# A change to a kernel

A Trainium2 kernel in raw Bass. Each change is traced through the code before it is run; then its result is given, and at the end why.

## The inputs

The reference program's inputs, by name, type and shape:

~~~text
x: float32 [8, 100, 256]
ctx_2048: float32 [8, 1444, 256]
mask_1xSxS2_ff0: float32 [1, 100, 1444]
g_xattn: float32 [2]
g_ffn: float32 [2]
L0_xattn_Wq: float32 [256, 2048]
L0_xattn_bq: float32 [2048]
L0_xattn_Wk: float32 [256, 512]
L0_xattn_bk: float32 [512]
L0_xattn_Wv: float32 [256, 512]
L0_xattn_bv: float32 [512]
L0_xattn_Wo: float32 [2048, 256]
L0_xattn_qn_w: float32 [128]
L0_xattn_kn_w: float32 [128]
L0_ffn_gate_weight: float32 [8, 256]
L0_ffn_wi: float32 [8, 256, 1024]
L0_ffn_wo: float32 [8, 1024, 256]
L1_xattn_Wq: float32 [256, 256]
L1_xattn_bq: float32 [256]
L1_xattn_Wkv: float32 [256, 512]
L1_xattn_bkv: float32 [512]
L1_xattn_Wp: float32 [256, 256]
L1_xattn_bp: float32 [256]
L1_ffn_Wr: float32 [8, 256]
L1_ffn_Wg: float32 [8, 176, 256]
L1_ffn_Wu: float32 [8, 176, 256]
L1_ffn_Wd: float32 [8, 256, 176]
L1_ffn_Wsg: float32 [352, 256]
L1_ffn_Wsu: float32 [352, 256]
L1_ffn_Wsd: float32 [256, 352]
~~~

## The kernel

This version passes the check below. Parts that the changes do not touch are left out, as marked.

~~~python
from contextlib import ExitStack
import numpy as np
import concourse.bass as bass
from concourse import mybir
F32 = mybir.dt.float32
BF16 = mybir.dt.bfloat16
I16 = mybir.dt.int16
I32 = mybir.dt.int32
ALU = mybir.AluOpType
ACT = mybir.ActivationFunctionType
AX = mybir.AxisListType
P = 128
BANK = 512
B = 8
S = 100
T = B * S
NT = -(-T // P)
TR = T - (NT - 1) * P
SE = 1444
D = 256
DC = D // P
# ... lines 22 to 25 left out
class Space:
# ... lines 27 to 33 left out
    def sb(self, name, shape, dt=F32):
        return self.ctx.enter_context(self.nc.sbuf_tensor(f"{self.stage}_{name}", shape, dt))
    def ps(self, name, shape, dt=F32):
        return self.ctx.enter_context(self.nc.psum_tensor(f"{self.stage}_{name}", shape, dt))
# ... lines 38 to 68 left out
def layer_norm(nc, stage, ident, x_src, add_src, gate, x_dst, xnT, xrow=None):
    with ExitStack() as ctx:
# ... lines 71 to 79 left out
        dve_own, sqrted, normed, turned, evac, stored, var_ready = (
            sp.sem(n) for n in ("dve_own", "sqrted", "normed", "turned", "evac", "stored", "var_ready"))
# ... lines 82 to 85 left out
        def _(sp_):
# ... lines 87 to 94 left out
            if x_dst is not None:
                d_full, d_rest = token_tiles(x_dst)
                sp_.wait_ge(summed, 1)
                sp_.dma_start(d_full, x[:, 0:NT - 1, :]).then_inc(stored, 16)
                sp_.dma_start(d_rest, x[0:TR, NT - 1, :]).then_inc(stored, 16)
                sp_.wait_ge(stored, 32)
        @block.scalar
        def _(act):
# ... lines 103 to 105 left out
            if xnT is not None:
# ... lines 107 to 109 left out
        def _(dve):
# ... lines 111 to 117 left out
            if add is not None:
                dve.wait_ge(tanhed, 1)
                dve.scalar_tensor_tensor(out=x[:, :, :], in0=add[:, :, :], scalar=g[:, 1:2], in1=x[:, :, :],
                                         op0=ALU.mult, op1=ALU.add).then_inc(summed, 1)
                dve.wait_ge(summed, 1)
            if xnT is None:
                return
            own(dve.tensor_reduce(stat[:, 0, :], x[:, :, :], AX.X, ALU.add))
            own(dve.tensor_scalar(stat[:, 0, :], stat[:, 0, :], 1.0 / D, None, ALU.mult))
            if x_dst is not None:
                dve.wait_ge(stored, 32)
            own(dve.tensor_tensor(x[:, :, :], x[:, :, :], stat[:, 0, :].unsqueeze(2).to_broadcast([P, NT, D]), ALU.subtract))
            own(dve.tensor_tensor(sq[:, :, :], x[:, :, :], x[:, :, :], ALU.mult))
            own(dve.tensor_reduce(stat[:, 1, :], sq[:, :, :], AX.X, ALU.add))
            dve.tensor_scalar(stat[:, 1, :], stat[:, 1, :], 1.0 / D, LN_EPS, ALU.mult, ALU.add).then_inc(var_ready, 1)
            dve.wait_ge(sqrted, 1)
            own(dve.reciprocal(stat[:, 3, :], stat[:, 2, :]))
            dve.tensor_tensor(x[:, :, :], x[:, :, :], stat[:, 3, :].unsqueeze(2).to_broadcast([P, NT, D]),
                              ALU.mult).then_inc(normed, 1)
            for j in range(4):
                c, n0 = j // 2, 4 * (j % 2)
                w = min(4 * P, T - n0 * P)
                dve.wait_ge(turned, j + 1)
                dve.tensor_copy(xnT[:, c, n0 * P:n0 * P + w], xt[j][:, 0:w]).then_inc(evac, 1)
        @block.tensor
        def _(pe):
            if xnT is None:
                return
            pe.wait_ge(normed, 1)
            for j in range(4):
                c, n0 = j // 2, 4 * (j % 2)
                tiles = range(n0, min(n0 + 4, NT))
                for n in tiles:
                    rows = P if n < NT - 1 else TR
                    at = (n - n0) * P
                    mm = pe.transpose(xt[j][:, at:at + rows], x[0:rows, n, c * P:(c + 1) * P],
                                      ident[0:rows, 0:rows])
                mm.then_inc(turned, 1)
NH, NKV, HD = 16, 4, 128
KC = -(-SE // P)
KR = SE - (KC - 1) * P
SOFT = float(HD) ** -0.5
def attention0(nc, ident, xnT, ctxT, mask, Wq, bq, Wk, bk, Wv, bv, Wo, qn_w, kn_w, out):
    G = NH // NKV
    parts = [(n * BANK, min(BANK, SE - n * BANK)) for n in range(-(-SE // BANK))]
    NP = len(parts)
    NJ = 8
    NSQ = KC * NKV + NH
    TG = 4
    NG = KC // TG
    rows_of = lambda c: P if c < KC - 1 else KR
    with ExitStack() as ctx:
        sp = Space(nc, ctx, "a0")
        wq = sp.sb("wq", [P, DC, NH * HD])
        wk = sp.sb("wk", [P, DC, NKV * HD])
        wv = sp.sb("wv", [P, DC, NKV * HD])
        wo = sp.sb("wo", [P, NH, D])
        bk_all = sp.sb("bk", [P, NKV * HD])
        bv_all = sp.sb("bv", [P, NKV * HD])
        bq_all = sp.sb("bq", [S, NH, HD])
        qn_col = sp.sb("qn", [P, 2])
        kn_col = sp.sb("kn", [P, 1])
        maskt = sp.sb("mask", [S, SE])
        xb = sp.sb("xb", [P, DC, S])
        cx = sp.sb("ctx", [P, DC, SE])
        krow = sp.sb("krow", [P, KC, NKV * HD])
        KT = sp.sb("KT", [P, NKV, SE])
        V = sp.sb("V", [P, KC, NKV * HD])
        QO = sp.sb("QO", [P, NH, S])
        orow = sp.sb("orow", [S, NH, HD])
        prob = sp.sb("prob", [S, 2, SE])
        PT = sp.sb("PT", [P, NG, TG * S])
        kstat = sp.sb("kstat", [P, 4, KC * NKV])
        qstat = sp.sb("qstat", [S, 4, NH])
        soft = sp.sb("soft", [S, 4, NH])
        junk = sp.sb("junk", [P, NJ, HD])
        ores = sp.sb("ores", [S, D])
        psum = sp.ps("banks", [P, 8, BANK])
        flat = psum[:, :, :].rearrange("p b n -> p (b n)")
        bank = [psum[:, i, :] for i in range(8)]
        SB = [bank[0:3], bank[3:6]]
        score_of = [flat[0:S, 0:SE], flat[0:S, 3 * BANK:3 * BANK + SE]]
        BPT, BO = bank[6], bank[7]
        names = ("weights", "ctx_in", "x_in", "kv_ready", "kv_evac", "ctx_used", "x_used", "squared", "k_var",
                 "k_sd", "k_rs", "k_norm", "kt_ready", "kt_evac", "q_ready", "q_evac", "q_var", "q_sd",
                 "q_rs", "q_norm", "qt_ready", "qt_evac", "s_ready", "max_found", "max_done", "sum_turned", "exp_done", "pt_ready", "pt_evac",
                 "pv_done", "o_evac", "ot_ready", "ot_evac", "wo_ready", "wo_evac", "stored", "set_up", "own")
        (weights, ctx_in, x_in, kv_ready, kv_evac, ctx_used, x_used, squared, k_var, k_sd, k_rs, k_norm, kt_ready,
         kt_evac, q_ready, q_evac, q_var, q_sd, q_rs, q_norm, qt_ready, qt_evac, s_ready, max_found, max_done, sum_turned,
         exp_done, pt_ready, pt_evac, pv_done, o_evac, ot_ready, ot_evac, wo_ready, wo_evac, stored, set_up,
         own_) = (sp.sem(n) for n in names)
        passed = sp.sem("passed")
        N_WEIGHTS = 16 * 10
        block = ctx.enter_context(nc.Block())
        @block.sync
        def _(sync):
            sync.dma_start(wk[:, :, :], Wk.rearrange("(c p) n -> p c n", p=P)).then_inc(weights, 16)
            sync.dma_start(wv[:, :, :], Wv.rearrange("(c p) n -> p c n", p=P)).then_inc(weights, 16)
            sync.dma_start(bk_all[:, :], bk.to_broadcast([P, NKV * HD])).then_inc(weights, 16)
            sync.dma_start(bv_all[:, :], bv.to_broadcast([P, NKV * HD])).then_inc(weights, 16)
            sync.dma_start(wq[:, :, :], Wq.rearrange("(c p) n -> p c n", p=P)).then_inc(weights, 16)
            sync.dma_start(bq_all[:, :, :].rearrange("p h d -> p (h d)"), bq.to_broadcast([S, NH * HD])).then_inc(weights, 16)
            sync.dma_start(qn_col[:, 0:1], qn_w).then_inc(weights, 16)
# ... lines 221 to 233 stand in the diff
            pe.wait_ge(weights, N_WEIGHTS)
            with pe.Fori(0, B) as b:
                pe.wait_ge(ctx_in, 16 * (b + 1))
                for c in range(KC):
                    n = rows_of(c)
                    for j, w in enumerate((wk, wv)):
                        if c < 3:
                            pe.wait_ge(wo_evac, b)
                        else:
                            pe.wait_ge(kv_evac, 2 * KC * b + 2 * (c - 3) + j + 1)
                        for k in range(DC):
                            mm = pe.matmul(SB[j][c % 3][0:n, :], cx[:, k, c * P:c * P + n], w[:, k, :],
                                           start=(k == 0), stop=(k == DC - 1))
                        mm.then_inc(kv_ready, 1)
                pe.nop().then_inc(ctx_used, 1)
                pe.wait_ge(x_in, 16 * (b + 1))
                pe.wait_ge(kv_evac, 2 * KC * (b + 1))
                for n in range(4):
                    for k in range(DC):
                        mm = pe.matmul(bank[n][0:S, :], xb[:, k, :], wq[:, k, n * BANK:(n + 1) * BANK],
                                       start=(k == 0), stop=(k == DC - 1))
                    mm.then_inc(q_ready, 1)
                pe.nop().then_inc(x_used, 1)
                for c in range(KC):
                    n = rows_of(c)
                    wait_apart(pe, k_norm, KC * b + c + 1, passed)
                    if c >= 2:
                        wait_apart(pe, kt_evac, KC * b + c - 1, passed)
                    for g in range(NKV):
                        mm = pe.transpose(bank[4 + c % 2][:, g * P:g * P + n], krow[0:n, c, g * HD:(g + 1) * HD],
                                          ident[0:n, 0:n])
                    mm.then_inc(kt_ready, 1)
                pe.wait_ge(q_norm, b + 1)
                for n in range(4):
                    for h in range(4):
                        mm = pe.transpose(bank[n][:, h * S:(h + 1) * S], orow[:, 4 * n + h, :], ident[0:S, 0:S])
                    mm.then_inc(qt_ready, 1)
                pe.wait_ge(qt_evac, 4 * (b + 1))
                pe.wait_ge(kt_evac, KC * (b + 1))
                def scores(h, n):
                    if n == 0 and h >= 2:
                        pe.wait_ge(max_done, NH * b + h - 1)
                    at, w = parts[n]
                    mm = pe.matmul(SB[h % 2][n][0:S, 0:w], QO[:, h, :], KT[:, h // G, at:at + w],
                                   start=True, stop=True)
                    if n == NP - 1:
                        mm.then_inc(s_ready, 1)
                def turn(h, g):
                    if g == 0:
                        pe.wait_ge(exp_done, NH * b + h + 1)
                    pe.wait_ge(pt_evac, NG * NH * b + NG * h + g)
                    for j in range(TG):
                        c = TG * g + j
                        n = rows_of(c)
                        mm = pe.transpose(BPT[0:n, j * S:(j + 1) * S], prob[:, h % 2, c * P:c * P + n],
                                          ident[0:S, 0:S])
                    mm.then_inc(pt_ready, 1)
                def weigh(h, g):
                    if g == 0:
                        pe.wait_ge(o_evac, NH * b + h)
                    pe.wait_ge(pt_evac, NG * NH * b + NG * h + g + 1)
                    for j in range(TG):
                        c = TG * g + j
                        n = rows_of(c)
                        mm = pe.matmul(BO[0:S, 0:HD], PT[0:n, g, j * S:(j + 1) * S],
                                       V[0:n, c, (h // G) * HD:(h // G + 1) * HD],
                                       start=(c == 0), stop=(c == KC - 1))
                    mm.then_inc(pv_done, 1)
                for h in range(2):
                    for n in range(NP):
                        scores(h, n)
                for h in range(NH):
                    turn(h, 0)
                    if h + 2 < NH:
                        scores(h + 2, 0)
                    turn(h, 1)
                    weigh(h, 0)
                    if h + 2 < NH:
                        scores(h + 2, 1)
                    turn(h, 2)
                    weigh(h, 1)
                    if h + 2 < NH:
                        scores(h + 2, 2)
                    weigh(h, 2)
                pe.wait_ge(o_evac, NH * (b + 1))
                for n in range(4):
                    for h in range(4):
                        mm = pe.transpose(bank[n][:, h * S:(h + 1) * S], orow[:, 4 * n + h, :], ident[0:S, 0:S])
                    mm.then_inc(ot_ready, 1)
                pe.wait_ge(ot_evac, 4 * (b + 1))
                for h in range(NH):
                    mm = pe.matmul(bank[4][0:S, 0:D], QO[:, h, :], wo[:, h, :], start=(h == 0), stop=(h == NH - 1))
                mm.then_inc(wo_ready, 1)
        @block.vector
        def _(dve):
            own0 = Chain(dve, own_)
            own0(dve.memset(kstat[:, :, :], 1.0))
            dve.wait_ge(weights, N_WEIGHTS)
            own0(dve.tensor_scalar(qn_col[:, 1:2], qn_col[:, 0:1], SOFT, None, ALU.mult))
            dve.nop().then_inc(set_up, 1)
            with dve.Fori(0, B) as b:
                if True:
                    for c in range(KC):
                        n = rows_of(c)
                        dve.wait_ge(kv_ready, 2 * KC * b + 2 * c + 1)
                        if c == 0:
                            dve.wait_ge(kt_ready, KC * b)
                        dve.tensor_tensor(krow[0:n, c, :], SB[0][c % 3][0:n, :], bk_all[0:n, :],
                                          ALU.add).then_inc(kv_evac, 1)
                        dve.wait_ge(kv_ready, 2 * KC * b + 2 * c + 2)
                        if c == 0:
                            dve.wait_ge(pv_done, NG * NH * b)
                        dve.tensor_tensor(V[0:n, c, :], SB[1][c % 3][0:n, :], bv_all[0:n, :],
                                          ALU.add).then_inc(kv_evac, 1)
                dve.wait_ge(squared, NSQ * b + KC * NKV)
                dve.tensor_scalar(kstat[:, 1, :], kstat[:, 0, :], 1.0 / HD, RMS_EPS, ALU.mult,
                                  ALU.add).then_inc(k_var, 1)
                dve.wait_ge(ot_ready, 4 * b)
                for n in range(4):
                    dve.wait_ge(q_ready, 4 * b + n + 1)
                    dve.tensor_tensor(orow[:, 4 * n:4 * n + 4, :],
                                      bank[n][0:S, :].rearrange("p (h d) -> p h d", h=4),
                                      bq_all[:, 4 * n:4 * n + 4, :], ALU.add).then_inc(q_evac, 1)
                dve.wait_ge(k_sd, b + 1)
                dve.reciprocal(kstat[:, 3, :], kstat[:, 2, :]).then_inc(k_rs, 1)
                dve.wait_ge(k_rs, b + 1)
                for c in range(KC):
                    n = rows_of(c)
                    for g in range(NKV):
                        i = dve.tensor_scalar(krow[0:n, c, g * HD:(g + 1) * HD], krow[0:n, c, g * HD:(g + 1) * HD],
                                              kstat[0:n, 3, c * NKV + g:c * NKV + g + 1], None, ALU.mult)
                    i.then_inc(k_norm, 1)
                dve.wait_ge(squared, NSQ * (b + 1))
                dve.tensor_scalar(qstat[:, 1, :], qstat[:, 0, :], 1.0 / HD, RMS_EPS, ALU.mult,
                                  ALU.add).then_inc(q_var, 1)
                dve.wait_ge(q_sd, b + 1)
                dve.reciprocal(qstat[:, 3, :], qstat[:, 2, :]).then_inc(q_rs, 1)
                dve.wait_ge(q_rs, b + 1)
                dve.tensor_tensor(orow[:, :, :], orow[:, :, :], qstat[:, 3, :].unsqueeze(2).to_broadcast([S, NH, HD]),
                                  ALU.mult).then_inc(q_norm, 1)
                def maximum(h):
                    wait_apart(dve, s_ready, NH * b + h + 1, passed)
                    if h >= 2:
                        wait_apart(dve, pt_ready, NG * NH * b + NG * (h - 1), passed)
                    dve.tensor_tensor_reduce(prob[:, h % 2, :], score_of[h % 2], maskt[:, :], 1.0, -HUGE,
                                             ALU.add, ALU.max, soft[:, 0, h:h + 1]).then_inc(max_found, 1)
                    dve.wait_ge(max_found, NH * b + h + 1)
                    dve.tensor_scalar(soft[:, 1, h:h + 1], soft[:, 0, h:h + 1], -1.0, None,
                                      ALU.mult).then_inc(max_done, 1)
                maximum(0)
                maximum(1)
                for h in range(NH):
# ... lines 386 to 399 stand in the diff
        @block.scalar
        def _(act):
            act.wait_ge(set_up, 1)
            with act.Fori(0, B) as b:
                for c in range(KC):
                    n = rows_of(c)
                    act.wait_ge(kv_evac, 2 * KC * b + 2 * c + 1)
                    for g in range(NKV):
                        m = c * NKV + g
                        if m >= NJ:
                            act.wait_ge(squared, NSQ * b + m - NJ + 1)
                        act.activation(junk[0:n, m % NJ, :], krow[0:n, c, g * HD:(g + 1) * HD], ACT.Square,
                                       accum_out=kstat[0:n, 0, m:m + 1]).then_inc(squared, 1)
                act.wait_ge(k_var, b + 1)
                act.activation(kstat[:, 2, :], kstat[:, 1, :], ACT.Sqrt).then_inc(k_sd, 1)
                for h in range(NH):
                    if h % 4 == 0:
                        act.wait_ge(q_evac, 4 * b + h // 4 + 1)
                    m = KC * NKV + h
                    act.wait_ge(squared, NSQ * b + m - NJ + 1)
                    act.activation(junk[0:S, m % NJ, :], orow[:, h, :], ACT.Square,
                                   accum_out=qstat[:, 0, h:h + 1]).then_inc(squared, 1)
                act.wait_ge(q_var, b + 1)
                act.activation(qstat[:, 2, :], qstat[:, 1, :], ACT.Sqrt).then_inc(q_sd, 1)
                for c in range(KC):
                    n = rows_of(c)
                    act.wait_ge(kt_ready, KC * b + c + 1)
                    act.activation(KT[:, :, c * P:c * P + n],
                                   bank[4 + c % 2].rearrange("p (g n) -> p g n", g=NKV)[:, :, 0:n],
                                   ACT.Copy, scale=kn_col[:, 0:1]).then_inc(kt_evac, 1)
                for n in range(4):
                    act.wait_ge(qt_ready, 4 * b + n + 1)
                    act.activation(QO[:, 4 * n:4 * n + 4, :].rearrange("p h s -> p (h s)"), bank[n][:, 0:4 * S],
                                   ACT.Copy, scale=qn_col[:, 1:2]).then_inc(qt_evac, 1)
                def exponential(h):
                    act.wait_ge(max_done, NH * b + h + 1)
                    act.activation(prob[:, h % 2, :], prob[:, h % 2, :], ACT.Exp, bias=soft[:, 1, h:h + 1],
                                   accum_out=soft[:, 2, h:h + 1]).then_inc(exp_done, 1)
                exponential(0)
                for h in range(NH):
                    for g in (0, 2):
                        act.wait_ge(pt_ready, NG * NH * b + NG * h + g + 1)
                        act.wait_ge(pv_done, NG * NH * b + max(NG * (h - 1) + g + 1, 0))
                        if g < NG - 1:
                            act.copy(PT[:, g, :], BPT[:, 0:TG * S]).then_inc(pt_evac, 1)
                            if h + 1 < NH:
                                exponential(h + 1)
                        else:
                            act.copy(PT[:, g, 0:(TG - 1) * S], BPT[:, 0:(TG - 1) * S])
                            act.copy(PT[0:KR, g, (TG - 1) * S:], BPT[0:KR, (TG - 1) * S:TG * S]).then_inc(pt_evac, 1)
                for n in range(4):
                    act.wait_ge(ot_ready, 4 * b + n + 1)
                    act.copy(QO[:, 4 * n:4 * n + 4, :].rearrange("p h s -> p (h s)"),
                             bank[n][:, 0:4 * S]).then_inc(ot_evac, 1)
E0, I0 = 8, 1024
CAP = int(np.floor(1.25 * T / E0))
CAP = max(CAP + CAP % 2, 4)
def route(sp, own, pe_logits, exped, logits, gate, small, top, E, index_weight):
    dve = own.eng
    G, work, prob_ = gate[:, 0], gate[:, 1], gate[:, 2]
    masks = [gate[:, 3 + i] for i in range(top)]
    wide = [P, NT, E]
    dve.wait_ge(pe_logits, 1)
    own(dve.tensor_copy(gate[:, 0, 0:NT - 1, :], logits[:, 0:NT - 1, :]))
    own(dve.tensor_copy(gate[0:TR, 0, NT - 1, :], logits[0:TR, NT - 1, :]))
    own(dve.tensor_reduce(small[:, 0, :], G, AX.X, ALU.max))
    own(dve.tensor_tensor(prob_, G, small[:, 0, :].unsqueeze(2).to_broadcast(wide), ALU.subtract))
    dve.nop().then_inc(exped[0], 1)
    for i in range(top):
        if i:
            own(dve.scalar_tensor_tensor(out=G, in0=masks[i - 1], scalar=-HUGE, in1=G, op0=ALU.mult, op1=ALU.add))
            own(dve.tensor_reduce(small[:, 0, :], G, AX.X, ALU.max))
        own(dve.tensor_tensor(work, G, small[:, 0, :].unsqueeze(2).to_broadcast(wide), ALU.is_equal))
        own(dve.tensor_tensor(work, work, index_weight, ALU.mult))
        own(dve.tensor_reduce(small[:, 1, :], work, AX.X, ALU.max))
        own(dve.tensor_tensor(masks[i], work, small[:, 1, :].unsqueeze(2).to_broadcast(wide), ALU.is_equal))
    dve.wait_ge(exped[1], 1)
    own(dve.tensor_reduce(small[:, 2, :], prob_, AX.X, ALU.add))
    own(dve.reciprocal(small[:, 3, :], small[:, 2, :]))
    own(dve.tensor_tensor(prob_, prob_, small[:, 3, :].unsqueeze(2).to_broadcast(wide), ALU.mult))
    return prob_, masks
def moe0(nc, ident, ones, xnT, xrow, gateT, wi, wo, out):
    HC = I0 // P
    W4 = 4 * CAP
    with ExitStack() as ctx:
        sp = Space(nc, ctx, "m0")
        gw = sp.sb("gw", [P, DC, E0])
        before = sp.sb("before", [P, P])
# ... lines 488 to 502 left out
        names = ("set_up", "loaded", "logits_ready", "to_exp", "exp_done", "own", "masked", "ranked", "spread",
                 "xd_ready", "xd_evac", "dt_ready", "dt_evac", "w_in", "h_ready", "gelu_done", "e_ready", "e_evac",
                 "ans_ready", "ans_evac", "stored", "pool_own")
        (set_up, loaded, logits_ready, to_exp, exp_done, own_, masked, ranked, spread, xd_ready, xd_evac,
         dt_ready, dt_evac, w_in, h_ready, gelu_done, e_ready, e_evac, ans_ready, ans_evac, stored,
# ... lines 508 to 523 left out
        def _(sync):
            sync.dma_start(gw[:, :, :], gateT.rearrange("(c p) e -> p c e", p=P)).then_inc(loaded, 16)
            with sync.Fori(0, E0 // 2) as i:
# ... lines 527 to 535 left out
            sync.dma_start(full, ans[:, 0:NT - 1, :]).then_inc(stored, 16)
            sync.dma_start(rest, ans[0:TR, NT - 1, :]).then_inc(stored, 16)
            sync.wait_ge(stored, 32)
        @block.vector
        def _(dve):
# ... lines 541 to 545 left out
            dve.nop().then_inc(masked, 1)
# ... lines 547 to 574 left out
            with dve.Fori(0, E0 // 2) as i:
# ... lines 576 to 584 left out
        def _(act):
            act.wait_ge(to_exp, 1)
            act.activation(gate[:, 2], gate[:, 2], ACT.Exp).then_inc(exp_done, 1)
            with act.Fori(0, E0 // 2) as i:
# ... lines 589 to 596 left out
        def _(pe):
            pe.wait_ge(loaded, 16)
            for n in range(NT):
                rows = P if n < NT - 1 else TR
                for k in range(DC):
                    mm = pe.matmul(logits[0:rows, n, :], xnT[:, k, n * P:n * P + rows], gw[:, k, :],
# ... lines 603 to 631 left out
            with pe.Fori(0, E0 // 2) as i:
# ... lines 633 to 662 left out
def moe1(nc, ident, xnT, WrT, Wgu, Wd, out):
    FN = F1 // FC1
    with ExitStack() as ctx:
# ... lines 666 to 679 left out
        names = ("set_up", "loaded", "logits_ready", "to_exp", "exp_done", "own", "w_in", "g_ready", "u_ready",
                 "silu_done", "gu_done", "o_ready", "o_done", "wcol_in", "stored", "weighted")
        (set_up, loaded, logits_ready, to_exp, exp_done, own_, w_in, g_ready, u_ready, silu_done, gu_done,
         o_ready, o_done, wcol_in, stored, weighted) = (sp.sem(n) for n in names)
# ... lines 684 to 695 left out
        def _(sync):
            sync.dma_start(gw[:, :, :], WrT.rearrange("(c p) e -> p c e", p=P)).then_inc(loaded, 16)
            with sync.Fori(0, NX1 // 2) as i:
# ... lines 699 to 705 left out
            sync.dma_start(full, acc[:, 0:NT - 1, :]).then_inc(stored, 16)
            sync.dma_start(rest, acc[0:TR, NT - 1, :]).then_inc(stored, 16)
            sync.wait_ge(stored, 32)
        @block.scalar
        def _(act):
            act.wait_ge(to_exp, 1)
            act.activation(gate[:, 2], gate[:, 2], ACT.Exp).then_inc(exp_done, 1)
            with act.Fori(0, NX1 // 2) as i:
# ... lines 714 to 723 left out
        def _(dve):
# ... lines 725 to 731 left out
            with dve.Fori(0, NX1 // 2) as i:
# ... lines 733 to 756 left out
        def _(pe):
            pe.wait_ge(loaded, 16)
            for n in range(NT):
                rows = P if n < NT - 1 else TR
                for k in range(DC):
                    mm = pe.matmul(logits[0:rows, n, :], xnT[:, k, n * P:n * P + rows], gw[:, k, :],
# ... lines 763 to 765 left out
            with pe.Fori(0, NX1 // 2) as i:
                for j in range(2):
                    pe.wait_ge(w_in, 64 * i + 32 * (j + 1))
                    for q in range(NQ):
                        c, half = q // 2, q % 2
                        m = NQ * j + q
                        for which, ready in ((0, g_ready), (1, u_ready)):
                            pe.wait_ge(gu_done, 2 * NQ * i + max(m - 1, 0))
                            for k in range(DC):
                                mm = pe.matmul(bank[2 * which + q % 2][0:FC1, 0:TH],
                                               wgu[:, j, k, which, c * FC1:(c + 1) * FC1],
                                               xnT[:, k, half * TH:(half + 1) * TH],
# ... lines 778 to 790 left out
RK = B * SE // NR
# ... lines 792 to 801 left out
def kv1(nc, ident, identb, ones, ctxT, Wkv, bkv, k_dram, v_dram, sv_dram):
    rows_of = lambda c: P if c < CH - 1 else CR
    C = H1 * HD1
    with ExitStack() as ctx:
# ... lines 806 to 808 left out
        cx = sp.sb("ctx", [P, DC, RK])
# ... lines 810 to 824 left out
        names = ("w_in", "cx_used", "kv_ready", "kv_evac", "own", "split", "turned", "t_evac",
                  "vm_ready", "vt_ready", "vd_done", "vs_ready", "stored", "id_done", "v_done", "sv_done")
        (w_in, cx_used, kv_ready, kv_evac, own_, split, turned, t_evac, vm_ready, vt_ready,
         vd_done, vs_ready, stored, id_done, v_done, sv_done) = (sp.sem(n) for n in names)
# ... lines 829 to 833 left out
        def _(sync):
            sync.dma_start(w[:, :, :], Wkv.rearrange("(c p) n -> p c n", p=P)).then_inc(w_in, 16)
            sync.dma_start(bias[:, :], bkv.to_broadcast([P, 2 * C])).then_inc(w_in, 16)
            with sync.Fori(0, NR) as r:
                for m in range(NM):
                    sync.wait_ge(cx_used, NM * r + m + 1)
                    at = m * BANK
                    sync.dma_start(cx[:, :, at:at + width[m]],
                                   ctxT[:, :, bass.ds(r * RK + at, width[m])].rearrange("c p n -> p c n")
# ... lines 843 to 851 left out
            sync.dma_start(sv_dram.rearrange("(c p) a -> p c a", p=P), vcol[:, :, 1:2],
                           allow_slow_non_contiguous=True).then_inc(stored, 16)
            sync.wait_ge(v_done, 1)
            sync.dma_start(v_dram.rearrange("h p c d -> p h (c d)"),
                           vint[:, :, :, :].rearrange("p h c d -> p h (c d)")).then_inc(stored, 16)
            sync.wait_ge(stored, 32)
# ... lines 858 to 866 left out
        def _(pe):
            pe.nop().then_inc(cx_used, NM)
            pe.wait_ge(w_in, 32)
            pe.wait_ge(id_done, 2)
            with pe.Fori(0, NR) as r:
# ... lines 872 to 883 left out
                for c in range(CH):
# ... lines 885 to 887 left out
                    if c < 3:
                        pe.wait_ge(kv_evac, CH * r)
                    else:
                        pe.wait_ge(kv_evac, CH * r + c - 2)
                    for k in range(DC):
                        mm = pe.matmul(psum[0:n, c % 3, :], cx[:, k, c * P:c * P + n], w[:, k, :],
                                       start=(k == 0), stop=(k == DC - 1))
                    mm.then_inc(kv_ready, 1)
                    if c % 4 == 3 or c == CH - 1:
                        pe.nop().then_inc(cx_used, 1)
# ... lines 898 to 910 left out
        def _(act):
            with act.Fori(0, NR) as r:
# ... lines 913 to 921 left out
        def _(dve):
# ... lines 923 to 927 left out
            with dve.Fori(0, NR) as r:
                own = Chain(dve, own_, (OWN * CH) * r)
                for c in range(CH):
                    n, b = rows_of(c), c % 2
                    k_, st, kh = kb[0:n, b, :], kst[0:n, b], khat[0:n, b, :]
                    dve.wait_ge(kv_ready, CH * r + c + 1)
                    own(dve.tensor_tensor(k_, psum[0:n, c % 3, 0:C], bias[0:n, 0:C], ALU.add))
                    dve.tensor_tensor(vrow[0:n, bass.ds(r * CH + c, 1), :].rearrange("p a d -> p (a d)"),
                                      psum[0:n, c % 3, C:2 * C], bias[0:n, C:2 * C], ALU.add).then_inc(kv_evac, 1)
# ... lines 937 to 952 left out
            dve.wait_ge(kv_evac, NR * CH)
# ... lines 954 to 958 left out
            dve.nop().then_inc(sv_done, 1)
# ... lines 960 to 963 left out
            dve.nop().then_inc(vd_done, 1)
# ... lines 965 to 975 left out
            dve.nop().then_inc(v_done, 1)
            dve.nop().then_inc(own_, 1)
def q1(nc, ident, xnT, Wq, bq, q_dram, nsq_dram, nsql_dram):
    C = H1 * HD1
    scale = float(HD1) ** -0.5
    with ExitStack() as ctx:
# ... lines 982 to 992 left out
        names = ("w_in", "q_ready", "q_evac", "own", "rep", "turned", "t_evac", "stored", "id_done", "nsq")
        (w_in, q_ready, q_evac, own_, rep, turned, t_evac, stored, id_done, nsq) = (
# ... lines 995 to 999 left out
        def _(sync):
# ... lines 1001 to 1003 left out
            sync.dma_start(nsq_dram, nsq_t[:, :, :].rearrange("p h n -> p (h n)")).then_inc(stored, 16)
            sync.dma_start(nsql_dram, st[0:TR, 3, NT - 1, :]).then_inc(stored, 16)
# ... lines 1006 to 1008 left out
            sync.wait_ge(stored, 32)
# ... lines 1010 to 1016 left out
        def _(pe):
            pe.wait_ge(w_in, 32)
            for n in range(NT):
                rows = rows_of(n)
                for k in range(DC):
                    mm = pe.matmul(psum[0:rows, n // 2, (n % 2) * C:(n % 2 + 1) * C], xnT[:, k, n * P:n * P + rows],
                                   w[:, k, :], start=(k == 0), stop=(k == DC - 1))
                mm.then_inc(q_ready, 1)
# ... lines 1025 to 1042 left out
        def _(dve):
# ... lines 1044 to 1046 left out
            for n in range(NT):
                rows = rows_of(n)
                if n % 2 == 0:
                    dve.wait_ge(q_ready, min(n + 2, NT))
# ... lines 1051 to 1064 left out
            dve.nop().then_inc(rep, 1)
            dve.nop().then_inc(own_, 1)
def attention1(nc, ident, q_dram, nsq_dram, nsql_dram, k_dram, v_dram, sv_dram, Wp, bp, out):
# ... lines 1068 to 1075 left out
    with ExitStack() as ctx:
# ... lines 1077 to 1101 left out
        names = ("w_in", "kv_in0", "kv_in1", "kl_in0", "kl_in1", "a_ready", "a_done", "max_found", "osc_done", "sq_done", "pool_own", "b_ready", "exp_done", "bias_done",
                 "conv_done", "pv_part", "o_evac", "own", "set_up", "aot_ready", "aot_evac",
                 "res_ready", "res_done", "stored")
        (w_in, kv_in0, kv_in1, kl_in0, kl_in1, a_ready, a_done, max_found, osc_done, sq_done, pool_own, b_ready, exp_done, bias_done, conv_done, pv_part,
         o_evac, own_, set_up, aot_ready, aot_evac, res_ready, res_done, stored) = (
# ... lines 1107 to 1122 left out
        def _(sync):
# ... lines 1124 to 1170 left out
            with sync.Fori(0, H1 // 2 - 1) as hp:
# ... lines 1172 to 1181 left out
            sync.dma_start(full, res[:, 0:NT - 1, :]).then_inc(stored, 16)
            sync.dma_start(rest, res[0:TR, NT - 1, :]).then_inc(stored, 16)
            sync.wait_ge(stored, 32)
        @block.gpsimd
        def _(pool):
# ... lines 1187 to 1193 left out
            pool.nop().then_inc(conv_done, NPL)
            with pool.Fori(0, NTILE // 2) as i:
# ... lines 1196 to 1208 left out
        def _(act):
            act.nop().then_inc(exp_done, 2)
            act.wait_ge(sq_done, 1)
            with act.Fori(0, NTILE // 4) as i:
# ... lines 1213 to 1226 left out
        def _(dve):
            own = Chain(dve, own_)
            dve.nop().then_inc(o_evac, 3)
            dve.wait_ge(w_in, 16 * N_WEIGHTS)
            dve.tensor_scalar(sq[:, :], nsq[:, :], -1.0, None, ALU.mult).then_inc(sq_done, 1)
            def maximum(tile, j, outputs_between=None, first=False):
                for k in range(NX):
                    dve.wait_ge(a_ready, NX * tile + k + 1)
                    dve.tensor_reduce(mx[:, j % 2, k:k + 1], psum[:, k % 3, 0:width[blocks[k][0]]], AX.X,
                                      ALU.max).then_inc(a_done, 1)
                    if k == 5 and outputs_between is not None:
                        outputs(*outputs_between)
                if not first:
                    dve.wait_ge(exp_done, NU * tile - 10)
                dve.wait_ge(a_done, NX * (tile + 1))
                dve.tensor_reduce(nb[:, j % 2, 0:1], mx[:, j % 2, :], AX.X, ALU.max).then_inc(max_found, 1)
                dve.wait_ge(max_found, tile + 1)
                dve.tensor_scalar(nb[:, j % 2, 1:2], nb[:, j % 2, 0:1], nsq[:, tile_col(tile)], LN255,
                                  ALU.mult, ALU.add).then_inc(bias_done, 1)
# ... lines 1246 to 1268 left out
            maximum(0, 0, first=True)
            maximum(1, 1, first=True)
            maximum(2, 2)
            with dve.Fori(0, NMAIN // 12 - 1) as i:
                for j in range(12):
                    maximum(12 * i + j + 3, j + 3, (12 * i + j, j, head_places(2 * i + j // 6, j % 6)))
            for t in range(NMAIN - 12, NTILE):
                places = head_places(t // 6, t % 6) if t < NMAIN else left_places(t - NMAIN)
                if t + 3 < NTILE:
                    maximum(t + 3, t + 3, (t, t, places))
# ... lines 1279 to 1291 left out
        def _(pe):
# ... lines 1293 to 1360 left out
            with pe.Fori(0, H1 // 2 - 1) as hp:
# ... lines 1362 to 1390 left out
def build_program(nc, a, out):
    def dram(name, shape, dt=F32):
        return nc.dram_tensor(name, shape, dt, kind="Internal").ap()
    xa, xb, xc = (dram(f"x_{n}", (T, D)) for n in "abc")
# ... lines 1395 to 1400 left out
    with ExitStack() as ctx:
        sp = Space(nc, ctx, "all")
        ident, ones, xnT = sp.sb("ident", [P, P]), sp.sb("ones", [P, P]), sp.sb("xnT", [P, DC, T])
        identb = sp.sb("identb", [P, P], BF16)
        constants(nc, ident, identb, ones)
        layer_norm(nc, "ln0", ident, a["x"], None, None, None, xnT)
        attention0(nc, ident, xnT, a["ctxT"], a["mask"], a["Wq0"], a["bq0"], a["Wk0"], a["bk0"], a["Wv0"], a["bv0"],
                   a["Wo0"], a["qn_w"], a["kn_w"], add0.rearrange("(b s) d -> b s d", b=B))
        with nc.sbuf_tensor("all_xrow", [P, NT, D], F32) as xrow:
            layer_norm(nc, "ln1", ident, a["x"], add0, a["g_xattn"][0:1, 0:1], xa, xnT, xrow)
            moe0(nc, ident, ones, xnT, xrow, a["gateT0"], a["wi0"], a["wo0"], add1)
        layer_norm(nc, "ln2", ident, xa, add1, a["g_ffn"][0:1, 0:1], xb, xnT)
        kv1(nc, ident, identb, ones, a["ctxT"], a["Wkv1"], a["bkv1"], k_dram, v_dram, sv_dram)
        q1(nc, ident, xnT, a["Wq1"], a["bq1"], q_dram, nsq_dram, nsql_dram)
        attention1(nc, ident, q_dram, nsq_dram, nsql_dram, k_dram, v_dram, sv_dram, a["Wp1"], a["bp1"], add2)
        layer_norm(nc, "ln3", ident, xb, add2, a["g_xattn"][0:1, 1:2], xc, xnT)
        moe1(nc, ident, xnT, a["gateT1"], a["Wgu1"], a["Wd1"], add3)
        layer_norm(nc, "end", ident, xc, add3, a["g_ffn"][0:1, 1:2], out, None)
def lay_out(i):
# ... lines 1420 to 1426 left out
    return {
        "x": i["x"].reshape(T, D),
        "ctxT": i["ctx_2048"].reshape(B * SE, DC, P).transpose(1, 2, 0),
        "mask": i["mask_1xSxS2_ff0"].reshape(S, SE),
# ... lines 1431 to 1439 left out
def kernel(**inputs):
# ... lines 1441 to 1449 left out
    return r.results[0]["out"].reshape(B, S, D)
~~~

## The check

Each version is built for the chip and then run in the instruction-level simulator with its race detector on. The run must end, and the outputs must be finite and agree with the reference within bounds. A version can fail by a data race, a semaphore race, a deadlock, NaN or inf, wrong values, a read of memory that it has not written, or a refusal by the build. The simulator fills memory that was never written with NaN and refuses most reads of bytes that still belong to an earlier tile.

## Change 1, to the kernel above

~~~diff
--- before.py
+++ after.py
@@ -221,13 +221,19 @@
             sync.dma_start(kn_col[:, :], kn_w).then_inc(weights, 16)
             sync.dma_start(maskt[:, :], mask).then_inc(weights, 16)
             sync.dma_start(wo[:, :, :], Wo.rearrange("(h p) n -> p h n", p=P)).then_inc(weights, 16)
-            with sync.Fori(0, B) as b:
+            def batch(b):
                 sync.wait_ge(ctx_used, b)
                 sync.dma_start(cx[:, :, :], ctxT[:, :, bass.ds(b * SE, SE)].rearrange("c p n -> p c n")).then_inc(ctx_in, 16)
                 sync.wait_ge(x_used, b)
                 sync.dma_start(xb[:, :, :], xnT[:, :, bass.ds(b * S, S)]).then_inc(x_in, 16)
+            sync.dma_start(cx[:, :, :], ctxT[:, :, 0:SE].rearrange("c p n -> p c n")).then_inc(ctx_in, 16)
+            sync.dma_start(xb[:, :, :], xnT[:, :, 0:S]).then_inc(x_in, 16)
+            with sync.Fori(0, B - 1) as b:
+                batch(b + 1)
                 sync.wait_ge(wo_evac, b + 1)
                 sync.dma_start(out[b], ores[:, :]).then_inc(stored, 16)
+            sync.wait_ge(wo_evac, B)
+            sync.dma_start(out[B - 1], ores[:, :]).then_inc(stored, 16)
             sync.wait_ge(stored, 16 * B)
         @block.tensor
         def _(pe):
@@ -386,14 +392,14 @@
                     dve.wait_ge(pt_ready, NG * NH * b + NG * h + 2)
                     dve.wait_ge(pv_done, NG * NH * b + max(NG * (h - 1) + 2, 0))
                     dve.tensor_copy(PT[:, 1, :], BPT[:, 0:TG * S]).then_inc(pt_evac, 1)
-                    if h + 2 < NH:
-                        maximum(h + 2)
                     dve.wait_ge(exp_done, NH * b + h + 1)
                     dve.reciprocal(soft[:, 3, h:h + 1], soft[:, 2, h:h + 1]).then_inc(sum_turned, 1)
                     dve.wait_ge(pv_done, NG * NH * b + NG * (h + 1))
                     dve.wait_ge(sum_turned, NH * b + h + 1)
                     dve.tensor_scalar(orow[:, h, :], BO[0:S, 0:HD], soft[:, 3, h:h + 1], None,
                                       ALU.mult).then_inc(o_evac, 1)
+                    if h + 2 < NH:
+                        maximum(h + 2)
                 dve.wait_ge(wo_ready, b + 1)
                 dve.wait_ge(stored, 16 * b)
                 dve.tensor_copy(ores[:, :], bank[4][0:S, 0:D]).then_inc(wo_evac, 1)
~~~

### Trace

1. The diff by hunk.
 - Hunk 1, sync queue: `cx` and `xb` for batch 0 are loaded ahead of the loop. `Fori(0, B - 1)` runs `batch(b + 1)`, then waits `wo_evac` and stores `out[b]`. The last store moves behind the loop. Touched: `cx`, `xb`, `ores`, `ctx_in`, `x_in`, `ctx_used`, `x_used`, `wo_evac`, `stored`.
 - Hunk 2, DVE queue: `maximum(h + 2)` moves from after the PT copy to after the `orow` write. Touched: `prob`, `soft`, score banks 0-2 and 3-5, `max_found`, `max_done`, `passed`.

2. Loop counts for hunk 1, B = 8. Before the loop, `ctx_in` and `x_in` each reach 16. Trip b=0 waits `ctx_used` 1, loads columns 1444:2888, waits `x_used` 1, loads 100:200, waits `wo_evac` 1 and stores out[0]. Trip 3 loads batch 4 and stores out[3]. Trip 6 loads batch 7 and stores out[6]. The tail waits `wo_evac` 8 and stores out[7]. This gives eight loads of each kind and eight stores, so `stored` ends at 128 = 16*B. Slices end at 11552 = B*SE and 800 = T, in bounds.

3. Can hunk 1 hang? PE batch b needs `ctx_in` 16(b+1), from trip b-1 or the preload. That trip also waits `wo_evac` b, but only after issuing both loads. Trip b's waits on `ctx_used` b+1 and `x_used` b+1 are met inside PE batch b, before its end; `wo_evac` b+1 needs `wo_ready` b+1, from PE batch b, and `stored` 16*b, issued in trip b-1. No cycle.

4. Can two loads share a count? The load making `ctx_in` 16(b+2) follows `ctx_used` b+1, which PE raises after passing `pe.wait_ge(ctx_in, 16 * (b + 1))`. The same holds for `x_in`/`x_used`. Stores stay single, as DVE waits `stored` 16*b before writing `ores` again. No wait can be met by mixed increments.

5. Is `cx` overwritten while matmuls still read it? Formerly trip b+1's load also followed `wo_evac`; now only `pe.nop().then_inc(ctx_used, 1)` releases it, and likewise `x_used` for `xb`. The Trainium skill's PSUM page warns that a nop's increment can fire while a matmul is in flight. On silicon this is a real exposure. For the check, kv1 gives a direct comparison: `pe.nop().then_inc(cx_used, 1)` comes right after the chunk's last matmul, and `sync.wait_ge(cx_used, NM * r + m + 1)` stands right before the DMA over those columns, with no printed second guard. That kernel passes the race detector, so its model appears to order such a nop behind the matmul. A residual risk remains.

6. Are other readers of `cx` or `xb` hit by the early load? Only the k/v matmuls read `cx`, all before the nop; only the q matmuls read `xb`, before theirs. `ores` is read by the store before DVE passes `stored` 16*(b+1). Clear.

7. Does hunk 2 deadlock? DVE trip h=0: copy PT1, `exp_done` 1, reciprocal, `pv_done` 3, `orow`, then maximum(2). `pv_done` 3 needs weigh(0,2), which needs `pt_evac` 3 from ACT's g=2 copy, which comes after exponential(1). That needs `max_done` 2, from maximum(1) before the loop. Trip h=7: ACT's exponential(8) needs maximum(8), at the end of DVE trip 6; that trip needs weigh(6,2), and ACT's copy for it precedes trip 7. PE's scores(9,0) needs `max_done` 8, from maximum(7) in trip 5. Trip 13 runs maximum(15); ACT trip 14 uses it. Trips 14 and 15 run none. All satisfiable.

8. Data under maximum(h+2) in its new place: it waits `s_ready` h+3 and `pt_ready` 3(h+1), so scores are complete and the turns of head h have read `prob[:, h % 2]`. Does any PE write meet its score banks? scores(h+4) waits `max_done` h+3. For h=13, the closing transposes into banks 0-3 wait `o_evac` 16, later than maximum(15) on DVE.

9. The pulled-forward `orow` write keeps its waits: `exp_done`, `sum_turned`, and `pv_done` 3(h+1). Bank 7 is rewritten only after `o_evac` h+1. `wait_apart` is left out, but its arguments do not change.

10. Hunk 2 costs overlap, not order. The riskiest access is the early `cx` reload, closed for the check by the nop increment on `ctx_used`, as the kv1 comparison indicates. The forecast is a pass, with a data race on `cx` as the main alternative.

Verdict before the run: it passes the check (chance of passing: 83 in 100).

### Result

The version failed with a data race.

~~~text
RaceCondition: Single-core race (core 0)
WRITE(a0_ctx) without proper synchronization with prior op READ(a0_ctx) which is PE instruction #53, but this WRITE is only synchronized with PE instructions through #50. The current op is SDMA packets on HWDGE queue of SP (qSPDynamicHW) engines 0,1,2,3,4,5,6,7,8,9,10,11,12,13,14,15 (#14 on engine 0).
Prior Instruction I-321 :  PE Matmult wait:S[a0_kv_evac]>=R[PE_tmp_318] out=[dt.float32@a0_banks_set+1536:[[4096, 128], [1, 512]]] in=[dt.float32@a0_wv_set:[[1024, 128], [1, 512]], dt.float32@a0_ctx_set+1152:[[2888, 128], [1, 128]]] start_tensor_calc=True stop_tensor_calc=False tile_size=(128, 128) tile_position=(0, 0) 
Current Instruction I-200 :  SP DMACopy out=[dt.float32@a0_ctx_set:[[2888, 128], [1444, 2], [1, 1444]], R64[SP_bcreg0_lo:SP_bcreg0_hi]] in=[dt.float32@in_ctxT_set:R[SP_tmp_198][[11552, 128], [1478656, 2], [1, 1444]], R64[SP_bcreg0_lo:SP_bcreg0_hi]] queue=qSPDynamicHW mode=Copy oob_is_err=True cce_op=AluOpType.bypass single_packet=False ant_dge_precooked=True  update:S[a0_ctx_in]+=16
~~~

## Trying a fix

Step 5 named the exposure but trusted a left-out-filled comparison with kv1. The reload of `cx` races with the `wv`, k=0 matmul at offset 1152, chunk 9. The last PE wait before the `ctx_used` nop asks `kv_evac` for 24b + 18, chunk 8's V; that fits "through #50", with chunk 9's first V matmul at #53. The nop adds no completion of chunks 9 to 11. Formerly the SP wait on `wo_evac` covered them; moving `batch(b + 1)` ahead of it exposed the nop. `x_used` has the same slip for `xb`. A repair needs completion counts: `kv_ready` gains 24 and `q_ready` 4 per batch, on the matmuls themselves, so SP can wait on them and keep the early loads.

~~~diff
--- before.py
+++ after.py
@@ -223,7 +223,7 @@
             sync.dma_start(wo[:, :, :], Wo.rearrange("(h p) n -> p h n", p=P)).then_inc(weights, 16)
             def batch(b):
-                sync.wait_ge(ctx_used, b)
+                sync.wait_ge(kv_ready, 2 * KC * b)
                 sync.dma_start(cx[:, :, :], ctxT[:, :, bass.ds(b * SE, SE)].rearrange("c p n -> p c n")).then_inc(ctx_in, 16)
-                sync.wait_ge(x_used, b)
+                sync.wait_ge(q_ready, 4 * b)
                 sync.dma_start(xb[:, :, :], xnT[:, :, bass.ds(b * S, S)]).then_inc(x_in, 16)
             sync.dma_start(cx[:, :, :], ctxT[:, :, 0:SE].rearrange("c p n -> p c n")).then_inc(ctx_in, 16)
@@ -252,5 +252,4 @@
                                            start=(k == 0), stop=(k == DC - 1))
                         mm.then_inc(kv_ready, 1)
-                pe.nop().then_inc(ctx_used, 1)
                 pe.wait_ge(x_in, 16 * (b + 1))
                 pe.wait_ge(kv_evac, 2 * KC * (b + 1))
@@ -260,5 +259,4 @@
                                        start=(k == 0), stop=(k == DC - 1))
                     mm.then_inc(q_ready, 1)
-                pe.nop().then_inc(x_used, 1)
                 for c in range(KC):
                     n = rows_of(c)
~~~

Each reload now follows the last matmul that reads its buffer. The counts are 24 and 4 times the batch number, both reached before that batch's end, so no deadlock appears. Later increments of either semaphore need the load issued behind the SP wait, so no semaphore race should arise. The two nop semaphores stay allocated but idle. What remains is a hidden fault from the moved `maximum(h + 2)`, whose printed waits look sufficient. Chance of passing: 90 in 100.

The patched version passed the check.

The run confirms that the patched version passes; it was not run on a chip. The patch cures the fault, since both reloads now follow the reading matmuls' own increments, and it gives up no part of the change. Moving the `ctx_used` nop behind `pe.wait_ge(kv_evac, 2 * KC * (b + 1))`, and the `x_used` nop behind `pe.wait_ge(q_norm, b + 1)`, should also serve, with later reloads, because each of those waits shows that the matmuls have completed; neither variant was run. No run tested the `xb` repair or the moved `maximum(h + 2)` alone.

## Why change 1 failed

The rule comes from the PSUM page of the Trainium skill: a nop's increment can fire while a matmul is in flight, whereas one attached to the matmul fires on its completion. Before the change, `sync.wait_ge(wo_evac, b + 1)` stood ahead of the next reload, behind every matmul of batch b. A chip is exposed too: the DMA may overwrite operands still being read. No run shows how often that would happen.

The trace in hindsight. Step 5 went wrong. It raised the right suspicion and cited the right rule, then closed it with "its model appears to order such a nop behind the matmul". That was inferred from `pe.nop().then_inc(cx_used, 1)` in kv1, whose sync loop is only partly printed (lines 843 to 851 are left out), so another wait there may order its reload; that kv1 passes does not show that the nop does. The printed rule, together with the early reload, decided the case already. Step 6's "all before the nop" is true of issue order only and does not show completion. Step 10 rests on step 5.

Step 4's counting holds, but it does not show that the reads have finished. Step 5 also named `xb` through `x_used`; the message does not report it. Steps 2, 3 and 7 are not contradicted: the patched version passes with the two preloads, `batch(b + 1)` and the moved `maximum(h + 2)` all in place.

To carry over. When a change moves a buffer's reload ahead of a late wait, check that the remaining release follows the completion of the last read: an increment on the last reading matmul itself or on a later one, or one behind a wait or an explicit drain that already shows that completion. On PE, a trailing nop's increment alone does not show that the matmuls before it have completed.
